# A change to a kernel

A Trainium2 kernel in raw Bass. Each change is traced through the code before it is run; then its result is given, and at the end why.

## The inputs

From the reference program:

~~~python
kernel_name = 'mk_adj_preln_d1_adj_r2_3eb7bd'
_drawn_inputs = setup_inputs
def setup_inputs(seed: int=0):
    np.random.seed(seed)
    _w = jnp.asarray
    def _rec_inputs():
        import jax
        import jax.numpy as jnp
        _gk = jax.random.key(seed)
        x = -0.0002928 + 1 * jax.random.normal(jax.random.fold_in(_gk, 1), (4096, 256), jnp.float32)
        _w = (1.0 + jnp.arange(4096, dtype=jnp.float32)) ** (-0.5)
        _w = _w / _w.mean()
        _pij = jnp.clip(0.000976562 * _w[:, None] * _w[None, :], 0.0, 1.0)
        _a = jax.random.uniform(jax.random.fold_in(_gk, 2), (4096, 4096)) < _pij
        adj = _a.astype(jnp.int32)
        return (x, adj)
    x, adj = _rec_inputs()
    def _L0_gnn_setup():
        import jax, jax.numpy as jnp
        import numpy as np
        N, D_IN, D_OUT = (4096, 256, 256)
        key = jax.random.key(seed)
        ks = jax.random.split(key, 8)
        scale_in = 1.0 / np.sqrt(D_IN)
        scale_cat = 1.0 / np.sqrt(2 * D_OUT)
        return {'x': jax.random.normal(ks[0], (N, D_IN), dtype=jnp.float32), 'adj': jax.random.randint(ks[1], (N, N), 0, 2, dtype=jnp.int32), 'W_self': jax.random.uniform(ks[2], (D_IN, D_OUT), jnp.float32, -scale_in, scale_in), 'b_self': jax.random.uniform(ks[3], (D_OUT,), jnp.float32, -scale_in, scale_in), 'W_nb': jax.random.uniform(ks[4], (D_IN, D_OUT), jnp.float32, -scale_in, scale_in), 'b_nb': jax.random.uniform(ks[5], (D_OUT,), jnp.float32, -scale_in, scale_in), 'W_comb': jax.random.uniform(ks[6], (2 * D_OUT, D_OUT), jnp.float32, -scale_cat, scale_cat), 'b_comb': jax.random.uniform(ks[7], (D_OUT,), jnp.float32, -scale_cat, scale_cat)}
    _L0_gnn_all = _L0_gnn_setup()
    _L0_gnn_in = {k: v for k, v in _L0_gnn_all.items() if k in ('W_self', 'b_self', 'W_nb', 'b_nb', 'W_comb', 'b_comb')}
    del _L0_gnn_all
    return {'x': x, 'adj': adj, 'L0_gnn_W_self': _L0_gnn_in['W_self'], 'L0_gnn_b_self': _L0_gnn_in['b_self'], 'L0_gnn_W_nb': _L0_gnn_in['W_nb'], 'L0_gnn_b_nb': _L0_gnn_in['b_nb'], 'L0_gnn_W_comb': _L0_gnn_in['W_comb'], 'L0_gnn_b_comb': _L0_gnn_in['b_comb']}
def setup_inputs(seed=0):
    import zlib
    import numpy as np
    out = dict(_drawn_inputs(seed))
    spreads = {}
    factors = {'L0_gnn_b_self': 5.977, 'L0_gnn_b_nb': 5.284, 'L0_gnn_b_comb': 3.14}
    for name, (base, spread) in spreads.items():
        noise = np.random.default_rng([zlib.crc32(name.encode()), seed]).standard_normal(out[name].shape)
        drawn = base * np.exp(spread * noise) if base else spread * noise
        out[name] = jnp.asarray(drawn.astype(out[name].dtype))
    for name, factor in factors.items():
        out[name] = (out[name] * factor).astype(out[name].dtype)
    return out
~~~

## The kernel

This version passes the check below. Parts that the changes do not touch are left out, as marked.

~~~python
from contextlib import ExitStack
import concourse.bass as bass
from concourse import mybir
ALU = mybir.AluOpType
ACT = mybir.ActivationFunctionType
F32 = mybir.dt.float32
F16 = mybir.dt.float16
I32 = mybir.dt.int32
P = 128
EPS = 1e-5
LIMIT = 256.0
MAGNITUDE = 0x7FFFFFFF
EXPONENT = 0x7F800000
# ... lines 14 to 20 stand in the diff
HALF = COLS // 2
WIDTHS = (HALF, COLS, COLS, COLS, HALF)
# ... lines 23 to 26 left out
LAST = (3, 11, 19, 27, 31)
UNITS = 32
# ... lines 29 to 35 stand in the diff
RING = 3
# ... lines 37 to 40 left out
QUARTERS = ((1, 1), (0, 0), (1, 0), (0, 1))
def block_of(u):
    return max(b for b in range(BLOCKS) if FIRST[b] <= u)
def gnn_kernel(nc, x_nat, x_turned, x_t, adj_t, w_near, w_own, out):
    D = 256
    KC = D // P
    rows_dram = nc.dram_tensor("rows_dram", (3, 32, P), F32, kind="Internal").ap()
    rd_dram = nc.dram_tensor("rd_dram", (BLOCKS, 2 * COLS), F32, kind="Internal").ap()
    with ExitStack() as ctx:
        def sb(name, shape, dt):
            return ctx.enter_context(nc.sbuf_tensor(name, shape, dt))
        def psum(name):
            return ctx.enter_context(nc.psum_tensor(name, [P, COLS], F32))
        def sem(name):
            return ctx.enter_context(nc.semaphore(name))
        xs = sb("xs", [P, GROUPS, 1024], F32)
# ... lines 57 to 59 left out
        parts = sb("parts", [P, 2, 8, 2, P], F32)
        h_t = sb("h_t", [P, 2, KC, COLS], F32)
        counts = sb("counts", [P, 2, COLS], F16)
# ... lines 63 to 86 stand in the diff
        steep_bias = sb("steep_bias", [P, 1], F32)
# ... lines 88 to 92 left out
        bias = sb("bias", [P, KC], F32)
        unscale_col = sb("unscale_col", [P, 1], F32)
        deg = sb("deg", [P, 8], F32)
# ... lines 96 to 104 stand in the diff
        b_comb_cols = own_w[:, 1028:1030]
        abs_wn = stage[:, 2304:2816].rearrange("p (c n) -> p c n", c=KC)
        share_left = stage[:, 2816:2944]
        share = stage[:, 2944:3072]
        unscale = stage[:, 3072:3200]
        rescale = stage[:, 3200:3328]
# ... lines 111 to 113 left out
        x_rows = [xs[:, g, :] for g in range(LATE)] + [raw_half(1 + (g - LATE) // 2, (g - LATE) % 2)
                                                       for g in range(LATE, GROUPS)]
# ... lines 116 to 121 stand in the diff
        x_wide = late[:, 0:2048].rearrange("p (h e n) -> p h e n", h=2, e=2)
        comb_wide = late[:, 2048:4096].rearrange("p (q n) -> p q n", q=4)
# ... lines 124 to 141 left out
        ps_wn, ps_ws, ps_colsum, ps_cols = bank[0], bank[1], bank[2], bank[3]
        def turn_bank(n):
            return bank[4 + n % 4]
        def z_bank(g, side):
            return turn_bank(6 * g + 2 + side) if g < LATE else bank[4 + side]
        def s_bank(g, half):
            if g in (0, 2):
                return bank[g + half]
            return turn_bank(6 * g + 6 + half) if g < LATE else bank[6 + half]
# ... lines 151 to 158 left out
        x_landed = [sem(f"x_landed{g}") for g in range(GROUPS)]
        turned_landed = [sem(f"turned_landed{g}") for g in range(GROUPS)]
        late_cleared = sem("late_cleared")
        columns_ready = sem("columns_ready")
        rows_ready = sem("rows_ready")
# ... lines 164 to 179 stand in the diff
        xt_last_landed = sem("xt_last_landed")
# ... lines 181 to 206 left out
        wn_ready = sem("wn_ready")
# ... lines 208 to 222 stand in the diff
        ht_ready = sem("ht_ready")
# ... lines 224 to 229 stand in the diff
        t_ready = sem("t_ready")
# ... lines 231 to 262 left out
        def _(sp):
            def load_x(g):
                sp.dma_start(x_rows[g], x_nat[g]).then_inc(x_landed[g], 16)
            def load_turned(g):
                sp.dma_start(xs[:, g, :], x_turned[g - LATE]).then_inc(turned_landed[g], 16)
            def load_raw(step):
# ... lines 269 to 278 stand in the diff
            load_x(6)
            load_x(7)
            load_turned(4)
            sp.wait_ge(moments_ready, 5)
            load_raw(1)
            load_turned(5)
            sp.wait_ge(moments_ready, 7)
            load_raw(2)
            load_turned(6)
            sp.wait_ge(moments_ready, 8)
# ... lines 289 to 292 left out
            for b in (BLOCKS - 2, BLOCKS - 1):
                for k, (side, half) in enumerate(QUARTERS):
                    sp.wait_ge(out_ready, 4 * b + k + 1)
                    sp.dma_start(out[:, half, side, x_cols(b)], x_out(b)[:, half, side, :]).then_inc(stored_last, 16)
# ... lines 297 to 372 stand in the diff
                i, slot = mean_place(g)
                pool.dma_start(mean_wide[:, (g - LATE) % 2, :],
                               rows_dram[i, 4 * slot:4 * slot + 4].rearrange("(o q) n -> o (q n)", o=1)
                               .broadcast_to([P, COLS])).then_inc(mean_landed[g], 16)
            def spread_rstd(i, first_g, n):
                slot = rstd_slot(first_g)
                batch, row = rstd_place(first_g)
# ... lines 380 to 385 stand in the diff
            nc.gpsimd.memset(half_neg[:], -0.5).then_inc(half_neg_ready, 1)
# ... lines 387 to 390 left out
            nc.gpsimd.memset(first[:], 0.0).then_inc(first_zero, 1)
# ... lines 392 to 420 stand in the diff
                c = n // P
# ... lines 422 to 429 left out
                if b < BLOCKS - 2:
                    for k, (side, half) in enumerate(QUARTERS):
                        pool.wait_ge(out_ready, 4 * b + k + 1)
                        pool.dma_start(out[:, half, side, x_cols(b)], x_out(b)[:, half, side, :]).then_inc(stored, 16)
# ... lines 434 to 436 left out
        def _(act):
            def normalise(g):
# ... lines 439 to 448 stand in the diff
                    if g >= 2 and side == 0:
                        act.wait_ge(low_ready, g - 1)
                    if g < LATE:
                        nc.scalar.copy(parts[:, g % 2, o:o + 2, :, :],
                                       z_bank(g, side)[:, :].rearrange("p (s h n) -> p h s n", s=2, h=2)
                                       ).then_inc(z_ready, 1)
                    else:
                        for s in range(2):
                            q = 2 * side + s
                            last = nc.scalar.activation(parts[:, g % 2, o:o + 2, s, :],
                                                        z_bank(g, side)[:, s * D:(s + 1) * D]
                                                        .rearrange("p (h n) -> p h n", h=2), ACT.Identity,
                                                        bias=zero_col[:, 0:1], scale=rstd[:, g, q:q + 1])
                        last.then_inc(z_ready, 1)
# ... lines 463 to 465 left out
            def store_rows(i, n):
                act.wait_ge(rows_ready, i + 1)
                for k in range(4):
                    act.dma_start(rows_dram[i, 0:n, 32 * k:32 * (k + 1)],
                                  rows[32 * k:32 * k + n, i, :]).then_inc(rows_stored[i], 16)
# ... lines 471 to 473 left out
            def take_s(g, half):
                act.wait_ge(s_in_psum, 2 * g + half + 1)
                nc.scalar.copy(xs[:, g, half * COLS:(half + 1) * COLS], s_bank(g, half)[:, :]).then_inc(s_ready, 1)
            def convert(step):
# ... lines 478 to 484 left out
                nc.scalar.activation(mask[:, u % RING, A11:A22 + 1, s * COLS:(s + 1) * COLS],
                                     raw[:, step % RAWS, :].rearrange("p (q n) -> p q n", q=4), ACT.Sigmoid,
                                     bias=steep_bias[:], scale=2 * STEEP).then_inc(converted, 1)
# ... lines 488 to 495 left out
            nc.scalar.activation(abs_wn.rearrange("p c n -> p (c n)"), ps_wn[:, :], ACT.Abs).then_inc(abs_ready, 1)
            nc.scalar.copy(wn_first.rearrange("p c n -> p (c n)"), ps_wn[:, :]).then_inc(wn_first_ready, 1)
            normalise(0)
# ... lines 499 to 507 stand in the diff
            take_high(0)
            take_s(1, 0)
            take_s(1, 1)
# ... lines 511 to 513 left out
            for g in range(2, GROUPS):
# ... lines 515 to 518 left out
                if g < LATE:
                    take_s(g, 0)
# ... lines 521 to 527 stand in the diff
            convert(9)
# ... lines 529 to 544 left out
            for c in range(4):
                last = nc.scalar.activation(spread[:, c * P:(c + 1) * P], ident[:], ACT.Relu, bias=zero_col[:, 0:1],
                                            scale=rdeg[:, c:c + 1])
            last.then_inc(diag_ready, 1)
# ... lines 549 to 553 left out
        def _(dve):
            def take_moments(g):
                dve.wait_ge(x_landed[g], 16)
# ... lines 557 to 588 stand in the diff
                mean = columns[:, i, 0:end_g - first_g, :]
# ... lines 590 to 608 stand in the diff
                h = h_of(g)
                nc.vector.tensor_tensor(h, h, mean_wide[:, (g - LATE) % 2, :].rearrange("p (c n) -> p c n", c=1)
                                        .broadcast_to([P, KC, COLS]), ALU.add).then_inc(mean_added, 1)
            def take_s(g):
                dve.wait_ge(rstd_landed[(g - LATE) // 2], 16)
                dve.wait_ge(s_in_psum, 2 * g + 2)
# ... lines 615 to 620 stand in the diff
                    nc.vector.tensor_copy(h_t[:, g % 2, c, :], turn_bank(6 * g - 2 + c)[:, :]).then_inc(ht_ready, 1)
            def take_ht_first(side):
                dve.wait_ge(ht_in_psum, side + 1)
                nc.vector.tensor_copy(h_t[:, 0, :, side * D:(side + 1) * D].rearrange("p c (q n) -> p c q n", q=2),
                                      turn_bank(side)[:, :].rearrange("p (q c n) -> p c q n", q=2, c=KC)
                                      ).then_inc(ht_ready, 1)
# ... lines 627 to 636 stand in the diff
                nc.vector.tensor_tensor(f[:, T1], f[:, B12], f[:, B11], ALU.subtract).then_inc(t1_ready, 1)
                nc.vector.tensor_tensor(f[:, T3], f[:, B22], f[:, B12], ALU.subtract)
                dve.wait_ge(t1_ready, g + 1)
                nc.vector.tensor_tensor(f[:, T2], f[:, B22], f[:, T1], ALU.subtract).then_inc(t2_ready, 1)
                dve.wait_ge(t2_ready, g + 1)
                nc.vector.tensor_tensor(f[:, T4], f[:, B21], f[:, T2], ALU.subtract).then_inc(t_ready, 1)
            def take_low(g):
                dve.wait_ge(high_ready, g + 1)
                t = slice(2 * g, 2 * g + 2)
                nc.vector.tensor_tensor(ops[:, :, t, 1, :], parts[:, g % 2, 0:7, :, :], ops[:, :, t, 0, :],
                                        ALU.subtract).then_inc(low_ready, 1)
            def a_side(u):
# ... lines 649 to 658 left out
                target = counts if first_of_block else counts_pair
# ... lines 660 to 728 left out
            def finish(b, k):
                side, half = QUARTERS[k]
                target = x_out(b)[:, half, side, :]
# ... lines 732 to 736 left out
                nc.vector.scalar_tensor_tensor(out=target, in0=quarter(b, side, half), scalar=0.0, in1=target,
                                               op0=ALU.max, op1=ALU.add).then_inc(out_ready, 1)
# ... lines 739 to 745 stand in the diff
                                    ALU.mult, ALU.max).then_inc(left_ready, 1)
            dve.wait_ge(left_ready, 1)
            nc.vector.scalar_tensor_tensor(out=share, in0=ps_colsum[:, P:D], scalar=1.0 / LIMIT, in1=share_left,
                                           op0=ALU.mult, op1=ALU.max).then_inc(share_ready, 1)
# ... lines 750 to 752 left out
            dve.wait_ge(unscale_ready, 1)
# ... lines 754 to 777 stand in the diff
            b_side(1)
            take_moments(6)
            take_moments(7)
            means(1, LATER, GROUPS)
            take_low(0)
            take_mean(3)
# ... lines 784 to 798 stand in the diff
                for b in range(BLOCKS - 1):
# ... lines 800 to 821 left out
            nc.vector.tensor_tensor(comb(b, 4), comb(b, 5), comb(b, 2), ALU.add).then_inc(c22_ready, 1)
            for k in range(4):
                add_self(b, k)
# ... lines 825 to 830 stand in the diff
                                            start=(m == 0), stop=(m == KC - 1))
                return last
            def transpose_first(side):
                for s in range(2):
                    k = 2 * s + side
                    pe.wait_ge(h_ready, 2 * side + s + 1)
                    for c in range(KC):
                        last = nc.tensor.transpose(turn_bank(side)[:, (2 * s + c) * P:(2 * s + c + 1) * P],
                                                   xs[:, 0, k * D + c * P:k * D + (c + 1) * P], ident[:])
                last.then_inc(ht_in_psum, 1)
            def transpose_h(g):
                pe.wait_ge(h_ready, 4 * g + 4)
                for c in range(KC):
# ... lines 844 to 851 stand in the diff
                            q = 2 * side + s
                            last = nc.tensor.transpose(turn_bank(n)[:, q * P:(q + 1) * P],
                                                       xs[:, g, k * D + c * P:k * D + (c + 1) * P], ident[:])
                    last.then_inc(ht_in_psum, 1)
            def make_z(g):
                w = wn_first if g == 0 else wn
                for side in range(2):
                    if g < LATE:
                        pe.wait_ge(ht_ready, side + 1 if g == 0 else 2 * g + 2)
# ... lines 861 to 867 stand in the diff
                        q = 2 * side + s
                        for c in range(KC):
                            last = nc.tensor.matmul(z_bank(g, side)[:, s * D:(s + 1) * D],
                                                    h_of(g)[:, c, q * P:(q + 1) * P], w[:, c, :],
                                                    start=(c == 0), stop=(c == KC - 1))
                    last.then_inc(z_in_psum, 1)
            def make_s(g, half):
                if g == 1:
                    pe.wait_ge(z_ready, 2 * g + half + 1)
                elif g == 2:
                    pe.wait_ge(cols_ready, 2)
# ... lines 879 to 885 stand in the diff
                last.then_inc(s_in_psum, 1)
            def bias_column(half):
                for c in range(2 * KC):
                    wc = wc_own if c < KC else wc_near
                    nc.tensor.matmul(ps_cols[:, half:half + 1], wc[:, c % KC, half * P:(half + 1) * P],
                                     b_cols[:, c:c + 1], start=(c == 0), stop=(c == 2 * KC - 1))
# ... lines 892 to 898 stand in the diff
                for p, slot, o in PRODUCTS:
                    if e == 0 and p in (P6, P7, P5, P3):
                        pe.wait_ge({P6: s2_ready, P7: s3_ready, P5: s1_ready, P3: s4_ready}[p], u + 1)
                    for s in range(2):
                        for part in range(2):
                            left = e * COLS + s * HALF
                            last = nc.tensor.matmul(product_out(0, p), ops[:, o, 2 * g + s, part, :],
# ... lines 906 to 938 left out
            def degrees(b):
# ... lines 940 to 944 left out
                for side in range(2):
                    for c in range(n):
                        sources = [(kind, s) for kind in ((0,) if side else (0, 1)) for s in range(COLS // WIDTHS[b])]
                        for i, (kind, s) in enumerate(sources):
                            left = s * WIDTHS[b]
                            if b == BLOCKS - 1:
                                rows = slice(left + c * P, left + (c + 1) * P)
                            else:
                                rows = slice(left + c, left + WIDTHS[b], n)
                            last = nc.tensor.matmul(misc[:, n * side + c:n * side + c + 1],
                                                    counts[:, kind, rows], ones_column[:],
                                                    start=(i == 0), stop=(i == len(sources) - 1))
                last.then_inc(deg_summed, 1)
# ... lines 958 to 966 stand in the diff
            pe.wait_ge(abs_ready, 1)
            for c in range(KC):
                last = nc.tensor.matmul(ps_colsum[:, 0:D], ones[:], abs_wn[:, c, :], start=(c == 0), stop=(c == KC - 1))
            last.then_inc(colsum_ready, 1)
# ... lines 971 to 981 stand in the diff
            pe.wait_ge(first_ready, 1)
# ... lines 983 to 992 left out
                    sum_group(g - LAG)
# ... lines 994 to 1000 stand in the diff
            def begin(u, p, taken, taken_first):
# ... lines 1002 to 1059 left out
def kernel(x, adj, L0_gnn_W_self, L0_gnn_b_self, L0_gnn_W_nb, L0_gnn_b_nb, L0_gnn_W_comb, L0_gnn_b_comb):
# ... lines 1061 to 1064 left out
    N, D = x.shape
    KC = D // P
# ... lines 1067 to 1078 left out
    columns = [np.asarray(b).reshape(KC, P).T for b in (L0_gnn_b_self, L0_gnn_b_nb)]
    def rows(w):
        return np.asarray(w).reshape(KC, P, D).transpose(1, 0, 2).reshape(P, KC * D)
    w_comb = np.asarray(L0_gnn_W_comb)
    arrays = {
        "x_nat": x_nat,
# ... lines 1085 to 1091 stand in the diff
    arrays = {name: np.ascontiguousarray(a) for name, a in arrays.items()}
# ... lines 1093 to 1099 left out
~~~

## The check

Each version is built for the chip and then run in the instruction-level simulator with its race detector on. The run must end, and the outputs must be finite and agree with the reference within bounds. A version can fail by a data race, a semaphore race, a deadlock, NaN or inf, wrong values, a read of memory that it has not written, or a refusal by the build. The simulator fills memory that was never written with NaN and refuses most reads of bytes that still belong to an earlier tile.

## Change 1, to the kernel above

~~~diff
--- before.py
+++ after.py
@@ -14,7 +14,7 @@
 INVERSE = 254 << 23
 TINY = 1e-30
 STEEP = 32.0
-WARM_UP = 10
+WARM_UP = 6
 PAIRS = 16
 GROUPS = 8
 COLS = 512
@@ -29,7 +29,7 @@
 LAG = 3
 LATE = 3
 LATER = 5
-LATE_CHAINS = ((3, 5), (5, 8))
+CHAINS = ((0, 2), (2, 3), (3, 5), (5, 8))
 CONVERSIONS = ((), (0,), (1,), (2, 3), (4,), (5,), (6, 7), ())
 SUMS = {2: 0, 4: 1, 6: 2, 7: 3}
 RAWS = 4
@@ -63,24 +63,13 @@
         counts_pair = sb("counts_pair", [P, 2, COLS], F16)
         w_all = sb("w_all", [P, 2, KC, D], F32)
         moments = sb("moments", [P, GROUPS, 4, 6], F32)
-        mean_sum = sb("mean_sum", [P, 4], F32)
-        mean_gap = sb("mean_gap", [P, 4], F32)
-        mean_neg = sb("mean_neg", [P, 4], F32)
-        half_gap = sb("half_gap", [P, 4], F32)
-        square_sum = sb("square_sum", [P, 4], F32)
-        within = sb("within", [P, 4], F32)
-        between = sb("between", [P, 4], F32)
-        var_eps = sb("var_eps", [P, 4], F32)
         half_neg = sb("half_neg", [P, 4], F32)
-        guess = sb("guess", [P, 2, 4], F32)
-        newton_a = sb("newton_a", [P, 4], F32)
-        newton_b = sb("newton_b", [P, 4], F32)
         rstd = sb("rstd", [P, GROUPS, 4], F32)
-        shift = sb("shift", [P, GROUPS, 4], F32)
-        late_a = sb("late_a", [P, GROUPS - LATE, 4], F32)
-        late_b = sb("late_b", [P, GROUPS - LATE, 4], F32)
-        late_var = sb("late_var", [P, GROUPS - LATE, 4], F32)
-        late_guess = sb("late_guess", [P, GROUPS - LATE, 4], F32)
+        shift = sb("shift", [P, LATE, 4], F32)
+        newton_a = sb("newton_a", [P, GROUPS, 4], F32)
+        newton_b = sb("newton_b", [P, GROUPS, 4], F32)
+        var_eps = sb("var_eps", [P, GROUPS, 4], F32)
+        guess = sb("guess", [P, GROUPS, 4], F32)
         columns = sb("columns", [P, 3, 8, 4], F32)
         rows = sb("rows", [P, 3, 32], F32)
         mean_wide = sb("mean_wide", [P, 2, COLS], F32)
@@ -96,9 +85,10 @@
         rdeg = sb("rdeg", [P, 8], F32)
         wn, ws = w_all[:, 0], w_all[:, 1]
         stage = mask[:, RING - 1, :, :].rearrange("p s n -> p (s n)").bitcast(F32)
-        near, own_w = stage[:, 0:1024], stage[:, 1024:2054]
-        wn_t = near[:, 0:512].rearrange("p (c n) -> p c n", c=KC)
-        wc_near = near[:, 512:1024].rearrange("p (c n) -> p c n", c=KC)
+        near = stage[:, 0:1024].rearrange("p (c k n) -> p c k n", c=KC, k=2)
+        own_w = stage[:, 1024:2054]
+        wn_t = near[:, :, 0, :]
+        wc_near = near[:, :, 1, :]
         ws_t = own_w[:, 0:512].rearrange("p (c n) -> p c n", c=KC)
         wc_own = own_w[:, 512:1024].rearrange("p (c n) -> p c n", c=KC)
         b_cols = own_w[:, 1024:1028]
@@ -116,6 +106,8 @@
         def mean_place(g):
             return (0, g - LATE) if g < LATER else (1, g - LATER)
         def rstd_place(g):
+            if g == 0:
+                return (0, LATER - LATE)
             return (1, 3 + g - LATE) if g < LATER else (2, g - LATER)
         rstd_wide = h_t[:, :, :, :].rearrange("p r c n -> p (r c) n")
         late = parts[:, :, :, :, :].rearrange("p r o s n -> p (r o s n)")
@@ -164,16 +156,10 @@
         rows_stored = [sem(f"rows_stored{i}") for i in range(3)]
         mean_landed = [sem(f"mean_landed{g}") for g in range(GROUPS)]
         mean_added = sem("mean_added")
-        late_sums_ready = sem("late_sums_ready")
-        late_between_ready = sem("late_between_ready")
-        late_var_ready = sem("late_var_ready")
-        late_guess_ready = sem("late_guess_ready")
-        late_newton_ready = sem("late_newton_ready")
-        late_rstd_ready = sem("late_rstd_ready")
-        rstd_landed = [sem(f"rstd_landed{i}") for i in range(3)]
+        rstd_landed = [sem(f"rstd_landed{i}") for i in range(4)]
         late_h_ready = sem("late_h_ready")
         late_summed = sem("late_summed")
-        near_landed = sem("near_landed")
+        near_landed = [sem(f"near_landed{c}") for c in range(KC)]
         own_landed = sem("own_landed")
         raw_landed = [sem(f"raw_landed{i}") for i in range(RAWS)]
         xt_landed = sem("xt_landed")
@@ -208,15 +194,13 @@
         cols_summed = sem("cols_summed")
         cols_ready = sem("cols_ready")
         moments_ready = sem("moments_ready")
-        sums_ready = sem("sums_ready")
-        spread_ready = sem("spread_ready")
+        chain_summed = sem("chain_summed")
         between_ready = sem("between_ready")
         var_ready = sem("var_ready")
         guess_ready = sem("guess_ready")
-        newton_a_ready = sem("newton_a_ready")
-        newton_b_ready = sem("newton_b_ready")
         newton_ready = sem("newton_ready")
         rstd_ready = sem("rstd_ready")
+        mean_summed = sem("mean_summed")
         shift_ready = sem("shift_ready")
         h_ready = sem("h_ready")
         ht_in_psum = sem("ht_in_psum")
@@ -224,6 +208,7 @@
         z_in_psum = sem("z_in_psum")
         z_ready = sem("z_ready")
         s_in_psum = sem("s_in_psum")
+        s_first_ready = sem("s_first_ready")
         s_ready = sem("s_ready")
         t1_ready = sem("t1_ready")
         t2_ready = sem("t2_ready")
@@ -269,10 +254,10 @@
                 if step >= RAWS:
                     sp.wait_ge(converted, step - RAWS + 1)
                 sp.dma_start(raw[:, step % RAWS, :], adj_t[step]).then_inc(raw_landed[step % RAWS], 16)
-            load_x(0)
-            sp.dma_start(near, w_near).then_inc(near_landed, 16)
+            for c in range(KC):
+                sp.dma_start(near[:, c].rearrange("p k n -> p (k n)"), w_near[c]).then_inc(near_landed[c], 16)
             sp.dma_start(own_w, w_own).then_inc(own_landed, 16)
-            for g in range(1, 6):
+            for g in range(6):
                 load_x(g)
             load_turned(3)
             load_raw(0)
@@ -297,76 +282,51 @@
             sp.wait_ge(stored_last, 128)
         @block.gpsimd
         def _(pool):
-            def normaliser(g):
+            def mean_of(g):
                 pool.wait_ge(moments_ready, g + 1)
-                if g == 1:
-                    pool.wait_ge(shift_ready, 1)
                 m = moments[:, g]
-                nc.gpsimd.tensor_tensor(mean_sum[:], m[:, :, 1], m[:, :, 4], ALU.add)
-                nc.gpsimd.tensor_tensor(mean_gap[:], m[:, :, 1], m[:, :, 4], ALU.subtract)
-                nc.gpsimd.tensor_tensor(square_sum[:], m[:, :, 2], m[:, :, 5], ALU.add).then_inc(sums_ready, 1)
-                pool.wait_ge(sums_ready, g + 1)
-                nc.gpsimd.tensor_scalar(within[:], square_sum[:], 1.0 / D, EPS, ALU.mult, ALU.add)
-                nc.gpsimd.tensor_scalar(mean_neg[:], mean_sum[:], -0.5, None, ALU.mult)
-                nc.gpsimd.tensor_scalar(half_gap[:], mean_gap[:], 0.5, None, ALU.mult).then_inc(spread_ready, 1)
-                pool.wait_ge(spread_ready, g)
-                nc.gpsimd.tensor_tensor(between[:], half_gap[:], half_gap[:], ALU.mult).then_inc(between_ready, 1)
-                pool.wait_ge(between_ready, g + 1)
-                nc.gpsimd.tensor_tensor(var_eps[:], between[:], within[:], ALU.add).then_inc(var_ready, 1)
-                pool.wait_ge(var_ready, g + 1)
-                nc.gpsimd.tensor_tensor(guess[:, 0, :], var_eps[:], half_neg[:], ALU.pow).then_inc(guess_ready, 1)
-                pool.wait_ge(guess_ready, g + 1)
-                for i in range(2):
-                    target = guess[:, 1, :] if i == 0 else rstd[:, g, :]
-                    nc.gpsimd.tensor_tensor(newton_a[:], var_eps[:], guess[:, i, :],
-                                            ALU.mult).then_inc(newton_a_ready, 1)
-                    pool.wait_ge(newton_a_ready, 2 * g + i + 1)
-                    nc.gpsimd.tensor_tensor(newton_b[:], newton_a[:], guess[:, i, :],
-                                            ALU.mult).then_inc(newton_b_ready, 1)
-                    pool.wait_ge(newton_b_ready, 2 * g + i + 1)
-                    nc.gpsimd.tensor_scalar(newton_a[:], newton_b[:], -0.5, 1.5,
-                                            ALU.mult, ALU.add).then_inc(newton_ready, 1)
-                    pool.wait_ge(newton_ready, 2 * g + i - 1)
-                    nc.gpsimd.tensor_tensor(target, newton_a[:], guess[:, i, :], ALU.mult).then_inc(rstd_ready, 1)
-                    pool.wait_ge(rstd_ready, 2 * g + i + 1)
-                nc.gpsimd.tensor_tensor(shift[:, g, :], mean_neg[:], rstd[:, g, :], ALU.mult).then_inc(shift_ready, 1)
-            def late_normaliser(j):
-                first_g, end_g = LATE_CHAINS[j]
+                nc.gpsimd.tensor_tensor(shift[:, g, :], m[:, :, 1], m[:, :, 4], ALU.add).then_inc(mean_summed, 1)
+            def mean_negated(g):
+                pool.wait_ge(mean_summed, g + 1)
+                return nc.gpsimd.tensor_scalar(shift[:, g, :], shift[:, g, :], -0.5, None, ALU.mult)
+            def chain_guess(j):
+                first_g, end_g = CHAINS[j]
                 n = end_g - first_g
                 pool.wait_ge(moments_ready, end_g)
-                late = slice(first_g - LATE, end_g - LATE)
-                m = moments[:, first_g:end_g]
-                nc.gpsimd.tensor_tensor(late_a[:, late], m[:, :, :, 1], m[:, :, :, 4], ALU.subtract)
-                nc.gpsimd.tensor_tensor(late_b[:, late], m[:, :, :, 2], m[:, :, :, 5], ALU.add).then_inc(late_sums_ready, 1)
-                pool.wait_ge(late_sums_ready, 2 * j + 1)
-                nc.gpsimd.tensor_scalar(late_var[:, late], late_b[:, late], 1.0 / D, EPS, ALU.mult, ALU.add)
-                nc.gpsimd.tensor_scalar(late_guess[:, late], late_a[:, late], 0.5, None,
-                                        ALU.mult).then_inc(late_sums_ready, 1)
-                pool.wait_ge(late_sums_ready, 2 * j + 2)
-                nc.gpsimd.tensor_tensor(late_a[:, late], late_guess[:, late], late_guess[:, late],
-                                        ALU.mult).then_inc(late_between_ready, 1)
-                pool.wait_ge(late_between_ready, j + 1)
-                nc.gpsimd.tensor_tensor(late_var[:, late], late_a[:, late], late_var[:, late],
-                                        ALU.add).then_inc(late_var_ready, 1)
-                pool.wait_ge(late_var_ready, j + 1)
-                nc.gpsimd.tensor_tensor(late_guess[:, late], late_var[:, late],
+                g = slice(first_g, end_g)
+                m = moments[:, g]
+                nc.gpsimd.tensor_tensor(newton_a[:, g], m[:, :, :, 1], m[:, :, :, 4], ALU.subtract)
+                nc.gpsimd.tensor_tensor(newton_b[:, g], m[:, :, :, 2], m[:, :, :, 5], ALU.add).then_inc(chain_summed, 1)
+                pool.wait_ge(chain_summed, 2 * j + 1)
+                nc.gpsimd.tensor_scalar(guess[:, g], newton_a[:, g], 0.5, None, ALU.mult)
+                nc.gpsimd.tensor_scalar(var_eps[:, g], newton_b[:, g], 1.0 / D, EPS,
+                                        ALU.mult, ALU.add).then_inc(chain_summed, 1)
+                pool.wait_ge(chain_summed, 2 * j + 2)
+                nc.gpsimd.tensor_tensor(newton_a[:, g], guess[:, g], guess[:, g], ALU.mult).then_inc(between_ready, 1)
+                pool.wait_ge(between_ready, j + 1)
+                nc.gpsimd.tensor_tensor(var_eps[:, g], newton_a[:, g], var_eps[:, g], ALU.add).then_inc(var_ready, 1)
+                pool.wait_ge(var_ready, j + 1)
+                nc.gpsimd.tensor_tensor(guess[:, g], var_eps[:, g],
                                         half_neg[:, :].rearrange("p (g q) -> p g q", g=1).broadcast_to([P, n, 4]),
-                                        ALU.pow).then_inc(late_guess_ready, 1)
-                pool.wait_ge(late_guess_ready, j + 1)
+                                        ALU.pow).then_inc(guess_ready, 1)
+            def chain_newton(j):
+                first_g, end_g = CHAINS[j]
+                g = slice(first_g, end_g)
+                pool.wait_ge(guess_ready, j + 1)
                 for i in range(2):
-                    target = late_guess[:, late] if i == 0 else rstd[:, first_g:end_g]
-                    nc.gpsimd.tensor_tensor(late_a[:, late], late_var[:, late], late_guess[:, late],
-                                            ALU.mult).then_inc(late_newton_ready, 1)
-                    pool.wait_ge(late_newton_ready, 6 * j + 3 * i + 1)
-                    nc.gpsimd.tensor_tensor(late_b[:, late], late_a[:, late], late_guess[:, late],
-                                            ALU.mult).then_inc(late_newton_ready, 1)
-                    pool.wait_ge(late_newton_ready, 6 * j + 3 * i + 2)
-                    nc.gpsimd.tensor_scalar(late_a[:, late], late_b[:, late], -0.5, 1.5,
-                                            ALU.mult, ALU.add).then_inc(late_newton_ready, 1)
-                    pool.wait_ge(late_newton_ready, 6 * j + 3 * i + 3)
-                    nc.gpsimd.tensor_tensor(target, late_a[:, late], late_guess[:, late],
-                                            ALU.mult).then_inc(late_rstd_ready, 1)
-                    pool.wait_ge(late_rstd_ready, 2 * j + i + 1)
+                    target = guess[:, g] if i == 0 else rstd[:, g]
+                    nc.gpsimd.tensor_tensor(newton_a[:, g], var_eps[:, g], guess[:, g], ALU.mult).then_inc(newton_ready, 1)
+                    pool.wait_ge(newton_ready, 6 * j + 3 * i + 1)
+                    nc.gpsimd.tensor_tensor(newton_b[:, g], newton_a[:, g], guess[:, g],
+                                            ALU.mult).then_inc(newton_ready, 1)
+                    pool.wait_ge(newton_ready, 6 * j + 3 * i + 2)
+                    nc.gpsimd.tensor_scalar(newton_a[:, g], newton_b[:, g], -0.5, 1.5,
+                                            ALU.mult, ALU.add).then_inc(newton_ready, 1)
+                    pool.wait_ge(newton_ready, 6 * j + 3 * i + 3)
+                    nc.gpsimd.tensor_tensor(target, newton_a[:, g], guess[:, g], ALU.mult).then_inc(rstd_ready, 1)
+                    pool.wait_ge(rstd_ready, 2 * j + i + 1)
+            def shift_by(g):
+                nc.gpsimd.tensor_tensor(shift[:, g, :], shift[:, g, :], rstd[:, g, :], ALU.mult).then_inc(shift_ready, 1)
             def spread_mean(g):
                 if g >= LATER:
                     pool.wait_ge(mean_added, g - LATER + 1)
@@ -380,6 +340,11 @@
                 pool.dma_start(rstd_wide[:, slot:slot + n, :],
                                rows_dram[batch, 4 * row:4 * (row + n)].rearrange("(o g q) n -> o g (q n)", o=1, q=4)
                                .broadcast_to([P, n, COLS])).then_inc(rstd_landed[i], 16)
+            def spread_first():
+                batch, row = rstd_place(0)
+                pool.dma_start(xs[:, 0, COLS:2 * COLS],
+                               rows_dram[batch, 4 * row:4 * row + 4].rearrange("(o q) n -> o (q n)", o=1)
+                               .broadcast_to([P, COLS])).then_inc(rstd_landed[3], 16)
             nc.gpsimd.memset(columns[:], 0.0).then_inc(late_cleared, 1)
             nc.gpsimd.memset(steep_bias[:], -STEEP).then_inc(steep_ready, 1)
             nc.gpsimd.memset(zero_col[:], 0.0).then_inc(zero_ready, 1)
@@ -392,29 +357,41 @@
             pool.wait_ge(first_zero, 1)
             nc.gpsimd.memset(first[0:1, :], 1.0).then_inc(first_ready, 1)
             pool.wait_ge(half_neg_ready, 1)
-            pool.wait_ge(var_ready, 1)
-            nc.gpsimd.tensor_tensor(guess[:, 0, :], var_eps[:], half_neg[:], ALU.pow).then_inc(guess_ready, 1)
-            for g in range(1, LATE):
-                normaliser(g)
-            late_normaliser(0)
+            mean_of(0)
+            mean_negated(0).then_inc(shift_ready, 1)
+            chain_guess(0)
+            mean_of(1)
+            mean_negated(1)
+            chain_newton(0)
+            shift_by(1)
+            chain_guess(1)
+            mean_of(2)
+            mean_negated(2)
+            chain_newton(1)
+            shift_by(2)
+            chain_guess(2)
             pool.wait_ge(rows_stored[0], 64)
             spread_mean(3)
             spread_mean(4)
+            pool.wait_ge(ht_in_psum, 2)
+            spread_first()
+            chain_newton(2)
+            chain_guess(3)
             pool.wait_ge(rows_stored[1], 64)
-            spread_mean(5)
             pool.wait_ge(s_in_psum, 4)
             spread_rstd(0, 3, 2)
-            late_normaliser(1)
+            spread_mean(5)
             spread_mean(6)
+            chain_newton(3)
             pool.wait_ge(rows_stored[2], 64)
             pool.wait_ge(s_in_psum, 6)
             spread_rstd(1, 5, 2)
             spread_mean(7)
-            pool.wait_ge(s_ready, 8)
+            pool.wait_ge(s_ready, 6)
             spread_rstd(2, 7, 1)
             pool.wait_ge(low_ready, GROUPS)
             pool.dma_start(x_out(0), x_t[:, :, :, x_cols(0)]).then_inc(xt_landed, 16)
-            pool.wait_ge(s_ready, 2 * GROUPS)
+            pool.wait_ge(s_ready, 2 * GROUPS - 2)
             pool.dma_start(x_last, x_t[:, :, :, x_cols(BLOCKS - 1)]).then_inc(xt_last_landed, 16)
             for b in range(BLOCKS - 1):
                 n = WIDTHS[b]
@@ -439,10 +416,11 @@
                 act.wait_ge(shift_ready, g + 1)
                 for k in (0, 2, 1, 3):
                     nc.scalar.activation(xs[:, g, k * D:(k + 1) * D], xs[:, g, k * D:(k + 1) * D], ACT.Relu,
-                                         bias=shift[:, g, k:k + 1], scale=rstd[:, g, k:k + 1]).then_inc(h_ready, 1)
+                                         bias=shift[:, g, k:k + 1],
+                                         scale=rstd[:, g, k:k + 1] if g > 0 else 1.0).then_inc(h_ready, 1)
             def take_z(g):
                 if g >= LATE:
-                    act.wait_ge(late_rstd_ready, 2 if g < LATER else 4)
+                    act.wait_ge(rstd_ready, 6 if g < LATER else 8)
                 for side in range(2):
                     o = B21 if side else B11
                     act.wait_ge(z_in_psum, 2 * g + side + 1)
@@ -499,9 +477,7 @@
             act.wait_ge(ws_folded, 1)
             nc.scalar.copy(ws.rearrange("p c n -> p (c n)"), ps_ws[:, :]).then_inc(ws_ready, 1)
             normalise(1)
-            take_s(0, 0)
-            take_s(0, 1)
-            store_rows(0, 8)
+            store_rows(0, 12)
             normalise(2)
             act.wait_ge(zero_ready, 1)
             take_z(1)
@@ -521,7 +497,7 @@
                     take_s(g, 1)
                 if g + 2 < GROUPS:
                     make_h(g + 2)
-                if g == LATER - 1:
+                if g == LATE:
                     store_rows(2, 12)
             take_high(GROUPS - 1)
             convert(8)
@@ -557,32 +533,6 @@
                 for k in range(4):
                     last = nc.vector.bn_stats(moments[:, g, k, :], x_rows[g][:, k * D:(k + 1) * D])
                 last.then_inc(moments_ready, 1)
-            def normaliser(g):
-                dve.wait_ge(moments_ready, g + 1)
-                m = moments[:, g]
-                nc.vector.tensor_tensor(mean_sum[:], m[:, :, 1], m[:, :, 4], ALU.add)
-                nc.vector.tensor_tensor(mean_gap[:], m[:, :, 1], m[:, :, 4], ALU.subtract)
-                nc.vector.tensor_tensor(square_sum[:], m[:, :, 2], m[:, :, 5], ALU.add).then_inc(sums_ready, 1)
-                dve.wait_ge(sums_ready, g + 1)
-                nc.vector.tensor_scalar(within[:], square_sum[:], 1.0 / D, EPS, ALU.mult, ALU.add)
-                nc.vector.scalar_tensor_tensor(out=between[:], in0=mean_gap[:], scalar=0.25, in1=mean_gap[:],
-                                               op0=ALU.mult, op1=ALU.mult).then_inc(between_ready, 1)
-                dve.wait_ge(between_ready, g + 1)
-                nc.vector.tensor_tensor(var_eps[:], within[:], between[:], ALU.add).then_inc(var_ready, 1)
-                dve.wait_ge(guess_ready, g + 1)
-                for i in range(2):
-                    target = guess[:, 1, :] if i == 0 else rstd[:, g, :]
-                    nc.vector.tensor_tensor(newton_a[:], var_eps[:], guess[:, i, :],
-                                            ALU.mult).then_inc(newton_a_ready, 1)
-                    dve.wait_ge(newton_a_ready, 2 * g + i + 1)
-                    nc.vector.scalar_tensor_tensor(out=newton_b[:], in0=newton_a[:], scalar=-0.5, in1=guess[:, i, :],
-                                                   op0=ALU.mult, op1=ALU.mult).then_inc(newton_b_ready, 1)
-                    dve.wait_ge(newton_b_ready, 2 * g + i + 1)
-                    nc.vector.scalar_tensor_tensor(out=target, in0=newton_b[:], scalar=1.5, in1=guess[:, i, :],
-                                                   op0=ALU.add, op1=ALU.mult).then_inc(rstd_ready, 1)
-                    dve.wait_ge(rstd_ready, 2 * g + i + 1)
-                nc.vector.scalar_tensor_tensor(out=shift[:, g, :], in0=mean_sum[:], scalar=-0.5, in1=rstd[:, g, :],
-                                               op0=ALU.mult, op1=ALU.mult).then_inc(shift_ready, 1)
             def means(i, first_g, end_g):
                 dve.wait_ge(moments_ready, end_g)
                 g = slice(first_g, end_g)
@@ -590,19 +540,22 @@
                 if i == 0:
                     dve.wait_ge(late_cleared, 1)
                 nc.vector.tensor_tensor(mean, moments[:, g, :, 1], moments[:, g, :, 4], ALU.add).then_inc(late_summed, 1)
-                if i == 1:
-                    dve.wait_ge(late_rstd_ready, 2)
+                dve.wait_ge(rstd_ready, 2 if i == 0 else 6)
+                if i == 0:
+                    nc.vector.tensor_copy(columns[:, 0, 2, :].rearrange("p (e s) -> p e s", e=2),
+                                          rstd[:, 0, :].rearrange("p (s e) -> p e s", e=2)).then_inc(columns_ready, 1)
+                else:
                     nc.vector.tensor_copy(columns[:, 1, 3:5, :], rstd[:, LATE:LATER, :]).then_inc(columns_ready, 1)
                 dve.wait_ge(late_summed, i + 1)
                 nc.vector.tensor_scalar(mean, mean, -0.5, None, ALU.mult).then_inc(columns_ready, 1)
-                turn(i, 2 * i + 1)
+                turn(i, 2 * i + 2)
             def turn(i, ready):
                 dve.wait_ge(columns_ready, ready)
                 nc.vector.transpose(rows[:, i, :], columns[:, i, :, :].rearrange("p g q -> p (g q)")).then_inc(rows_ready, 1)
             def turn_rstd():
-                dve.wait_ge(late_rstd_ready, 4)
+                dve.wait_ge(rstd_ready, 8)
                 nc.vector.tensor_copy(columns[:, 2, 0:3, :], rstd[:, LATER:GROUPS, :]).then_inc(columns_ready, 1)
-                turn(2, 4)
+                turn(2, 5)
             def take_mean(g):
                 dve.wait_ge(turned_landed[g], 16)
                 dve.wait_ge(mean_landed[g], 16)
@@ -615,6 +568,12 @@
                 for half in range(2):
                     nc.vector.tensor_tensor(xs[:, g, half * COLS:(half + 1) * COLS], s_bank(g, half)[:, :],
                                             rstd_wide[:, rstd_slot(g), :], ALU.mult).then_inc(s_ready, 1)
+            def take_s_first():
+                dve.wait_ge(rstd_landed[3], 16)
+                dve.wait_ge(s_in_psum, 2)
+                for half in range(2):
+                    nc.vector.tensor_tensor(xs[:, 0, half * COLS:(half + 1) * COLS], s_bank(0, half)[:, :],
+                                            xs[:, 0, COLS:2 * COLS], ALU.mult).then_inc(s_first_ready, 1)
             def take_ht(g):
                 for c in range(KC):
                     dve.wait_ge(ht_in_psum, 2 * g + c + 1)
@@ -627,10 +586,16 @@
             def take_z_first(side):
                 o = B21 if side else B11
                 dve.wait_ge(z_in_psum, side + 1)
-                nc.vector.tensor_tensor(parts[:, 0, o:o + 2, :, :],
-                                        turn_bank(2 + side)[:, :].rearrange("p (s h n) -> p h s n", s=2, h=2),
-                                        rescale.rearrange("p (h s n) -> p h s n", h=1, s=1).broadcast_to([P, 2, 2, P]),
-                                        ALU.mult).then_inc(z_ready, 1)
+                dve.wait_ge(rstd_ready, 2)
+                for s in range(2):
+                    q = 2 * s + side
+                    last = nc.vector.scalar_tensor_tensor(
+                        out=parts[:, 0, o:o + 2, s, :],
+                        in0=turn_bank(2 + side)[:, s * D:(s + 1) * D].rearrange("p (h n) -> p h n", h=2),
+                        scalar=rstd[:, 0, q:q + 1],
+                        in1=rescale.rearrange("p (h n) -> p h n", h=1).broadcast_to([P, 2, P]),
+                        op0=ALU.mult, op1=ALU.mult)
+                last.then_inc(z_ready, 1)
             def b_side(g):
                 f = parts[:, g % 2]
                 dve.wait_ge(z_ready, 2 * g + 2)
@@ -739,7 +704,6 @@
             nc.vector.memset(ones[:], 1.0).then_inc(ones_ready, 1)
             nc.vector.memset(ones_column[:], 1.0).then_inc(column_ready, 1)
             take_moments(0)
-            normaliser(0)
             take_moments(1)
             dve.wait_ge(colsum_ready, 1)
             nc.vector.tensor_scalar(share_left, ps_colsum[:, 0:P], 1.0 / LIMIT, TINY,
@@ -754,24 +718,24 @@
             nc.vector.tensor_scalar(rescale.bitcast(I32), unscale.bitcast(I32), -1.0, float(INVERSE),
                                     ALU.mult, ALU.add).then_inc(rescale_ready, 1)
             take_ht_first(0)
+            take_moments(2)
             take_ht_first(1)
-            take_moments(2)
             dve.wait_ge(rescale_ready, 1)
-            take_z_first(0)
             for half in range(2):
                 for c in range(KC):
                     part = slice(half * P, (half + 1) * P)
                     last = nc.vector.tensor_tensor(wn[:, c, part],
                                                    ps_wn[:, c * D + half * P:c * D + (half + 1) * P], rescale, ALU.mult)
             last.then_inc(wn_ready, 1)
-            take_z_first(1)
             take_moments(3)
             take_moments(4)
             means(0, LATE, LATER)
+            take_z_first(0)
+            take_ht(1)
+            take_z_first(1)
             dve.wait_ge(cols_summed, 1)
             nc.vector.tensor_tensor(bias[:], ps_cols[:, 0:2], b_comb_cols, ALU.add).then_inc(cols_ready, 1)
             nc.vector.tensor_copy(unscale_col[:, :], ps_cols[:, 2:3]).then_inc(cols_ready, 1)
-            take_ht(1)
             b_side(0)
             take_moments(5)
             take_ht(2)
@@ -784,15 +748,17 @@
             take_mean(4)
             for g in range(2, GROUPS):
                 b_side(g)
+                take_low(g - 1)
+                if g == 2:
+                    take_s_first()
+                if g >= LATE:
+                    take_s(g)
+                if g == LATE:
+                    turn_rstd()
                 if LATER <= g + 2 < GROUPS:
                     take_mean(g + 2)
-                take_low(g - 1)
                 if g in SUMS:
                     a_side(SUMS[g])
-                if g == LATE:
-                    turn_rstd()
-                if g >= LATE:
-                    take_s(g)
             take_low(GROUPS - 1)
             for u in range(FIRST[1], UNITS):
                 a_side(u)
@@ -825,6 +791,12 @@
                 finish(b, k)
         @block.tensor
         def _(pe):
+            def fold_near(m):
+                pe.wait_ge(near_landed[m], 16)
+                for c in range(KC):
+                    last = nc.tensor.matmul(ps_wn[:, c * D:(c + 1) * D], wn_t[:, m, c * P:(c + 1) * P], wc_near[:, m, :],
+                                            start=(m == 0 and c == 0), stop=(m == KC - 1 and c == KC - 1))
+                return last
             def fold(w_t, wc, target, c):
                 for m in range(KC):
                     last = nc.tensor.matmul(target[:, c * D:(c + 1) * D], w_t[:, m, c * P:(c + 1) * P], wc[:, m, :],
@@ -844,8 +816,6 @@
                     n = 6 * g - 2 + c
                     if g == 2:
                         pe.wait_ge(z_ready, c + 1)
-                    elif g > 2:
-                        pe.wait_ge(s_ready, 2 * (g - 2) + c + 1)
                     for side in range(2):
                         for s in range(2):
                             k = 2 * s + side
@@ -861,7 +831,7 @@
                     else:
                         pe.wait_ge(late_h_ready, g - LATE + 1)
                     if g == LATE:
-                        pe.wait_ge(s_ready, 2 + side + 1)
+                        pe.wait_ge(s_ready, side + 1)
                     elif g > LATE:
                         pe.wait_ge(z_ready, 2 * (g - 1) + side + 1)
                     for s in range(2):
@@ -879,7 +849,7 @@
                 elif g == LATE:
                     pe.wait_ge(z_ready, 2 * (g - 1) + half + 1)
                 elif g > LATE:
-                    pe.wait_ge(s_ready, 2 * (g - 1) + half + 1)
+                    pe.wait_ge(s_ready, 2 * (g - 2) + half + 1)
                 for c in range(KC):
                     last = nc.tensor.matmul(s_bank(g, half)[:, :], ws[:, c, half * P:(half + 1) * P],
                                             h_of(g)[:, c, :], start=(c == 0), stop=(c == KC - 1))
@@ -892,7 +862,8 @@
             def sum_group(g):
                 u, e = g // 2, g % 2
                 if g == 0:
-                    pe.wait_ge(s_ready, 6)
+                    pe.wait_ge(s_first_ready, 2)
+                    pe.wait_ge(s_ready, 4)
                 if e == 0:
                     pe.wait_ge(converted, 2 * u + 2)
                 pe.wait_ge(low_ready, g + 1)
@@ -958,9 +929,8 @@
             pe.wait_ge(ones_ready, 1)
             for _ in range(WARM_UP):
                 nc.tensor.matmul(ps_colsum[:, 0:P], ones[:], ones[:], start=True, stop=True)
-            pe.wait_ge(near_landed, 16)
-            for c in range(KC):
-                last = fold(wn_t, wc_near, ps_wn, c)
+            for m in range(KC):
+                last = fold_near(m)
             last.then_inc(wn_folded, 1)
             pe.wait_ge(own_landed, 16)
             bias_column(0)
@@ -971,11 +941,12 @@
             pe.wait_ge(ident_ready, 1)
             for c in range(KC):
                 last = fold(ws_t, wc_own, ps_ws, c)
-                transpose_first(c)
             last.then_inc(ws_folded, 1)
+            transpose_first(0)
+            bias_column(1)
+            transpose_first(1)
             pe.wait_ge(wn_first_ready, 1)
             make_z(0)
-            bias_column(1)
             pe.wait_ge(ws_ready, 1)
             pe.wait_ge(wn_ready, 1)
             make_s(0, 0)
@@ -994,7 +965,7 @@
             for g in range(GROUPS - LAG, GROUPS - 1):
                 sum_group(g)
             pe.wait_ge(column_ready, 1)
-            pe.wait_ge(s_ready, 2 * GROUPS)
+            pe.wait_ge(s_ready, 2 * GROUPS - 2)
             degrees(0)
             sum_group(GROUPS - 1)
             pe.wait_ge(z_ready, 2 * GROUPS)
@@ -1085,7 +1056,7 @@
         "x_turned": x_turned,
         "x_t": x_t,
         "adj_t": np.concatenate(steps, axis=0),
-        "w_near": np.concatenate([rows(np.asarray(L0_gnn_W_nb).T), rows(w_comb[D:])], axis=1),
+        "w_near": np.concatenate([np.asarray(L0_gnn_W_nb).T.reshape(KC, P, D), w_comb[D:].reshape(KC, P, D)], axis=2),
         "w_own": np.concatenate([rows(np.asarray(L0_gnn_W_self).T), rows(w_comb[:D]), *columns,
                                  np.asarray(L0_gnn_b_comb).reshape(KC, P).T], axis=1),
     }
~~~

### Trace

1. The diff in order.
 - `WARM_UP` 10→6, and `CHAINS` now covers groups 0-7.
 - Small tiles are replaced by per-group `newton_a/b`, `var_eps`, `guess` and `shift`.
 - `near` is split per `c`, with `near_landed[c]`.
 - `rstd_place(0)` is (0,2), and `rstd_landed` has 4 entries.
 - New semaphores: `chain_summed`, `mean_summed`, `s_first_ready`.
 - SP loads the weights first.
 - Pool: `mean_of`, `chain_guess`, `chain_newton`, `shift_by`, `spread_first`.
 - ACT: group 0 is normalised with scale 1.0, its `take_s(0,*)` is gone, `store_rows(0, 8)` becomes `store_rows(0, 12)`, and `store_rows(2)` moves.
 - DVE: `normaliser` is gone, `means` copies rstd of group 0, and `take_s_first`, a new `take_z_first` and a new order are added.
 - PE: `fold_near`, `s_ready` targets lowered by 2, and transposes moved.
 - Host: `w_near` becomes (2,128,512).

2. Weights. `near` is [P, c, k, n]. DMA c fills 512 floats from `w_near[c]`, which joins `W_nb.T` and `w_comb[D:]` on axis 2, so `wn_t[:, m]` and `wc_near[:, m]` match the old `rows` layout. `fold_near(0)` waits on `near_landed[0]`, and m=1 on the other. Only (m=0,c=0) carries `start`. It clears the bits of the whole 2 KiB bank, so (m=0,c=1) overwrites and both m=1 matmuls add. The Trainium skill's PSUM page gives this idiom for groups in disjoint columns. Closed.

3. Pool chains. Chain 0 covers groups 0-1 and waits `moments_ready` 2. `chain_summed` takes 1,2 / 3,4 / 5,6 / 7,8 against waits 2j+1 and 2j+2. `newton_ready` ends chain 0 at 6 and chain 3 at 24, with waits 6j+3i+1..3. `rstd_ready` ends the chains at 2, 4, 6, 8. `shift[:,1]` is negated, followed by chain 0's waited instructions on the same partitions, then `shift_by(1)`. Core k only rereads its own partitions. `shift_ready` goes 1, 2, 3, matching `normalise(g)`. The variance `(gap/2)^2 + sum/D + EPS` equals the removed one.

4. Group 0 arithmetic. h becomes relu(x-mean). Z is multiplied by `rstd[:,0,q]` with q=2s+side, the k used in `transpose_first`. S needs rstd per column in order (side,s). `means(0)` copies `(s e) -> e s` into `columns[:,0,2,:]`, flat entries 8-11. `store_rows(0, 12)` stores them, and `spread_first` reads rows 8:12. `columns_ready` is 2 after `means(0)`, 4 after `means(1)`, 5 after `turn_rstd`; the waits are 2, 4, 5. Values agree.

5. Does the broadcast overwrite live data? `spread_first` writes `xs[:,0,512:1024]` after `ht_in_psum` 2, when both transposes have read `xs[:,0]`. `take_s_first` half 0 writes columns 0:512 and reads 512:1024; half 1 then works elementwise in place. It waits `rstd_landed[3]` and `s_in_psum` 2. Operands are one PSUM and one SBUF, legal for VectorE. PE's `sum_group(0)` waits `s_first_ready` 2.

6. `s_ready` without group 0: groups 1,2 from ACT give 1-4, groups 3-7 from DVE give 5-14. `make_z(3)` waits 1,2 (banks 4,5 held by s(1)). `make_s(4)` waits 5,6, `make_s(7)` waits 11,12. Pool waits 6 before reusing group 3's rstd slot, and the final waits are 14. Is DVE's first increment after ACT's fourth? `take_s(3)` follows `b_side(3)`, which waits `z_ready` 8. ACT's `take_z` for group 3 belongs to the loop iteration after the one containing `take_s(2, 1)`, although its exact line is omitted. The numbers agree.

7. Stalls. `means(0)` waits `rstd_ready` 2, needing only moments 0-1. `means(1)` waits 6; Pool reaches it after rows batch 0 and `spread_first`. `take_s(3)` needs rows batch 1 and `s_in_psum` 8. `turn_rstd` needs chain 3, preceded by `spread_mean(5)` and `(6)`, which need `mean_added` 1 and 2 from before the loop. `take_mean(5)` then gives 3 for `spread_mean(7)`. `take_s(7)` needs PE's iteration 7, whose earlier sums need, of the `a_side` calls, only `a_side(0)` and `a_side(1)`. No cycle is visible.

8. `z_ready` has two incrementing engines: DVE for group 0 (1,2) and ACT from group 1 (3,4...). The old order was `take_z_first(0)`, ..., `take_z_first(1)`, ..., `take_ht(1)`. `make_z(1)` waits `ht_ready` 4, which came from `take_ht(1)`. ACT's `take_z(1)` waits `z_in_psum` 3. So ACT's first increment stood behind both DVE increments.

9. The new order is `take_z_first(0)`, `take_ht(1)`, `take_z_first(1)`. Now `ht_ready` reaches 4 with `z_ready` at 1. PE can run `make_z(1)` side 0 into bank 4, `z_in_psum` reaches 3, and ACT takes it and increments `z_ready` to 2. Nothing printed puts `take_z_first(1)` before this: `take_z(1)` has no `low_ready` wait (g<2), and `make_z(1)` has no `z_ready` wait.

10. Who waits on 2? `transpose_h(2)`, c=1, waits `z_ready` 2 to reuse bank 7, which `take_z_first(1)` reads. `b_side(0)` waits 2 to read `parts[:,0]`. Either could be met by ACT's increment in place of DVE's. An order would exist if PE issued `transpose_h(2)` before `make_z(1)`; that loop is in omitted lines. The printed numbering has z(1) at `turn_bank(8)`, ht(2) at 10 and s(1) at 12, which suggests z(1) comes first but does not prove it.

11. Bank 7 itself: if ACT's increment releases `transpose_h(2)`, a PE write meets DVE's read of bank 7. In likely timing DVE is far ahead, so values would survive; the ordering defect is the semaphore's.

12. Remaining places. `rescale` lives in `mask[:,2]`, and step 4 converts there only in ACT's iteration 4, after group 0 is consumed. `bias_column(1)` runs with both weights landed. Space changes are small.

13. Weighing. Counts, layouts and stalls agree. The one opening is the swap of `take_ht(1)` ahead of `take_z_first(1)`, which removes the last printed order between DVE's second and ACT's first `z_ready` increments. The omitted PE loop could restore it, so confidence is moderate. The forecast is a semaphore race on `z_ready`.

Verdict before the run: it fails with a semaphore race (chance of passing: 47 in 100).

### Result

The version failed with a semaphore race.

~~~text
SemaphoreRace: Activation (I-460) increments semaphore 188:z_ready from 2 to 3 and is not ordered after DVE (I-842)'s wait for it >= 2, which can be met by DVE (I-837) (incremented it to 2) and also by this update: on hardware the wait may pass after either.
~~~

## Trying a fix

Steps 9 and 10 found it: `take_ht(1)` placed before `take_z_first(1)` lets ACT's I-460 count (2 to 3) run unordered with DVE's I-837 and with I-842, the wait for 2 in `b_side(0)`. The repair tried here orders I-837 first; restoring this one pair covers `transpose_h(2)` too.

~~~diff
--- before.py
+++ after.py
@@ -732,6 +732,6 @@
             means(0, LATE, LATER)
             take_z_first(0)
+            take_z_first(1)
             take_ht(1)
-            take_z_first(1)
             dve.wait_ge(cols_summed, 1)
             nc.vector.tensor_tensor(bias[:], ps_cols[:, 0:2], b_comb_cols, ALU.add).then_inc(cols_ready, 1)
~~~

`make_z(1)` waits `ht_ready` 4, which now follows both group 0 increments of `z_ready` in DVE's order, so ACT's first increment comes after the two that every wait for 2 counted. `take_z_first(1)` needs only `z_in_psum` 2 and `rstd_ready` 2, neither of which needs `take_ht(1)`, so no cycle appears. Counts and space are unchanged. The remaining risk is a second fault that the first hid, likely in the reordered broadcasts or omitted loop lines. Chance of passing: 86 in 100.

The patched version passed the check.

The run confirms that the fault is gone and that it hid no second one in the simulator; the patched version was not run on a chip. The patch cures it. It gives up the change's move of `take_ht(1)` ahead of `take_z_first(1)`, and keeps the rest. No other printed place shows the same slip.

## Why change 1 failed

The deciding rule is settled from the tools' source: an increment that a wait did not count is safe when it is ordered after that wait, or after the increments that the wait counted. ACT's was ordered after neither. In the kernel before the change `take_z_first(1)` stood ahead of `take_ht(1)`, so `ht_ready` 4, which `make_z(1)` waits for, protected these waits.

Harm on a chip is unclear (not run). In the failing version two DVE instructions stand between `take_z_first(1)` and `b_side(0)`, and the Trainium skill's VectorE page measured one intervening op as enough. The other waiter, `transpose_h(2)` overwriting bank 7, depends on an omitted PE loop.

The trace in hindsight. The forecast before the run was right. Steps 8 to 10 decided it, and they hold: the order that step 8 found in the old kernel is one that the change removed. The result answers the doubt of step 10: no order in the omitted PE loop made up for it. Step 11 still rests on that loop, and step 12's conversion slot on left-out lines. The result does not settle whether bank 7 is ever met; the patched version closes that doubt too, as ACT's increment can no longer supply the 2.

To carry over. When instructions on one engine are reordered and two engines increment one semaphore, check whether a moved instruction's increment, of that semaphore or of another, was what held the second engine back. Then see, for each wait on the shared semaphore, that every increment it does not count is ordered after the wait or after the increments that it counts; right counts alone do not show this.
